# First version of a fused two-layer attention kernel (full spatial attention, then pooled non-local block) in raw Bass with split-float32r matmuls and hand-counted semaphores

A Trainium2 kernel in raw Bass, reviewed for correctness before it was run.

## The reference

~~~python
import numpy as np
import jax
import jax.numpy as jnp
def _softmax(x, axis=-1):
    return jax.nn.softmax(x, axis=axis)
def _gelu(x):
    return jax.nn.gelu(x, approximate=True)
def _silu(x):
    return jax.nn.silu(x)
def _sigmoid(x):
    return jax.nn.sigmoid(x)
def _layernorm(x, axis=-1, eps=1e-5):
    m = jnp.mean(x, axis=axis, keepdims=True)
    v = jnp.var(x, axis=axis, keepdims=True)
    return (x - m) / jnp.sqrt(v + eps)
def _scatter_add(tgt, idx, src, axis=0):
    return tgt.at[idx].add(src)
def _segment_sum(src, seg, n):
    return jax.ops.segment_sum(src, seg, n)
kernel_name = 'mk_conv_seq_d2_conv_nchw256_95fe4f'
def setup_inputs(seed: int = 0):
    np.random.seed(seed)
    _w = jnp.asarray
    def _rec_inputs():
        import jax
        import jax.numpy as jnp
        _gk = jax.random.key(seed)
        x = -0.0002928 + 1 * jax.random.normal(jax.random.fold_in(_gk, 1), (4, 256, 64, 64), jnp.float32)
        return x
    x = _rec_inputs()
    def _L0_conv_setup():
        import jax, jax.numpy as jnp
        import numpy as np
        B, C, H, W = (4, 256, 64, 64)
        CQK = C // 8
        key = jax.random.key(seed)
        ks = jax.random.split(key, 4)
        scale = 0.02
        x = jax.random.normal(ks[0], (B, C, H, W), dtype=jnp.float32)
        Wq = jax.random.normal(ks[1], (CQK, C), dtype=jnp.float32) * scale
        bq = jnp.zeros((CQK,), dtype=jnp.float32)
        Wk = jax.random.normal(ks[2], (CQK, C), dtype=jnp.float32) * scale
        bk = jnp.zeros((CQK,), dtype=jnp.float32)
        Wv = jax.random.normal(ks[3], (C, C), dtype=jnp.float32) * scale
        bv = jnp.zeros((C,), dtype=jnp.float32)
        gamma = jnp.ones((1,), dtype=jnp.float32)
        return {'x': x, 'Wq': Wq, 'bq': bq, 'Wk': Wk, 'bk': bk, 'Wv': Wv, 'bv': bv, 'gamma': gamma}
    _L0_conv_all = _L0_conv_setup()
    _L0_conv_in = {k: v for k, v in _L0_conv_all.items() if k in ('Wq', 'bq', 'Wk', 'bk', 'Wv', 'bv', 'gamma', )}
    del _L0_conv_all
    def _L1_conv_setup():
        import jax, jax.numpy as jnp
        import numpy as np
        B, C, H, W = (8, 256, 64, 64)
        def conv1x1(x, w, b):
            return jnp.einsum('oc,nchw->nohw', w, x) + b[None, :, None, None]
        def maxpool2(x):
            return jax.lax.reduce_window(x, -jnp.inf, jax.lax.max, (1, 1, 2, 2), (1, 1, 2, 2), 'VALID')
        key = jax.random.key(seed)
        ks = jax.random.split(key, 10)
        d = C // 8
        dv = C // 2
        s = 0.05
        return {'x': jax.random.normal(ks[0], (B, C, H, W), jnp.float32), 'theta_w': jax.random.normal(ks[1], (d, C), jnp.float32) * s, 'theta_b': jax.random.normal(ks[2], (d,), jnp.float32) * s, 'phi_w': jax.random.normal(ks[3], (d, C), jnp.float32) * s, 'phi_b': jax.random.normal(ks[4], (d,), jnp.float32) * s, 'g_w': jax.random.normal(ks[5], (dv, C), jnp.float32) * s, 'g_b': jax.random.normal(ks[6], (dv,), jnp.float32) * s, 'out_w': jax.random.normal(ks[7], (C, dv), jnp.float32) * s, 'out_b': jax.random.normal(ks[8], (C,), jnp.float32) * s, 'gamma': jnp.array([0.3], jnp.float32)}
    _L1_conv_all = _L1_conv_setup()
    _L1_conv_in = {k: v for k, v in _L1_conv_all.items() if k in ('theta_w', 'theta_b', 'phi_w', 'phi_b', 'g_w', 'g_b', 'out_w', 'out_b', 'gamma', )}
    del _L1_conv_all
    return {
        "x": x,
        "L0_conv_Wq": _L0_conv_in["Wq"],
        "L0_conv_bq": _L0_conv_in["bq"],
        "L0_conv_Wk": _L0_conv_in["Wk"],
        "L0_conv_bk": _L0_conv_in["bk"],
        "L0_conv_Wv": _L0_conv_in["Wv"],
        "L0_conv_bv": _L0_conv_in["bv"],
        "L0_conv_gamma": _L0_conv_in["gamma"],
        "L1_conv_theta_w": _L1_conv_in["theta_w"],
        "L1_conv_theta_b": _L1_conv_in["theta_b"],
        "L1_conv_phi_w": _L1_conv_in["phi_w"],
        "L1_conv_phi_b": _L1_conv_in["phi_b"],
        "L1_conv_g_w": _L1_conv_in["g_w"],
        "L1_conv_g_b": _L1_conv_in["g_b"],
        "L1_conv_out_w": _L1_conv_in["out_w"],
        "L1_conv_out_b": _L1_conv_in["out_b"],
        "L1_conv_gamma": _L1_conv_in["gamma"],
    }
def reference(x, L0_conv_Wq, L0_conv_bq, L0_conv_Wk, L0_conv_bk, L0_conv_Wv, L0_conv_bv, L0_conv_gamma, L1_conv_theta_w, L1_conv_theta_b, L1_conv_phi_w, L1_conv_phi_b, L1_conv_g_w, L1_conv_g_b, L1_conv_out_w, L1_conv_out_b, L1_conv_gamma):
    import jax
    import jax.numpy as jnp
    def _L0_conv_ref(x, Wq, bq, Wk, bk, Wv, bv, gamma):
        import jax, jax.numpy as jnp
        import numpy as np
        B, C, H, W = (4, 256, 64, 64)
        CQK = C // 8
        b, c, h, w = x.shape
        n = h * w
        xf = x.reshape(b, c, n)
        q = jnp.einsum('oc,bcn->bon', Wq, xf) + bq[:, None]
        k = jnp.einsum('oc,bcn->bon', Wk, xf) + bk[:, None]
        v = jnp.einsum('oc,bcn->bon', Wv, xf) + bv[:, None]
        scores = jnp.einsum('bci,bcj->bij', q, k)
        attn = jax.nn.softmax(scores, axis=1)
        out = gamma * jnp.einsum('bcn,bnm->bcm', v, attn) + xf
        return out.reshape(b, c, h, w)
    def _L1_conv_ref(x, theta_w, theta_b, phi_w, phi_b, g_w, g_b, out_w, out_b, gamma):
        import jax, jax.numpy as jnp
        import numpy as np
        B, C, H, W = (8, 256, 64, 64)
        def conv1x1(x, w, b):
            return jnp.einsum('oc,nchw->nohw', w, x) + b[None, :, None, None]
        def maxpool2(x):
            return jax.lax.reduce_window(x, -jnp.inf, jax.lax.max, (1, 1, 2, 2), (1, 1, 2, 2), 'VALID')
        n, c, h, w = x.shape
        N, M = (h * w, h // 2 * (w // 2))
        theta = conv1x1(x, theta_w, theta_b).reshape(n, c // 8, N).transpose(0, 2, 1)
        phi = maxpool2(conv1x1(x, phi_w, phi_b)).reshape(n, c // 8, M)
        energy = jnp.einsum('nid,ndj->nij', theta, phi)
        attention = jax.nn.softmax(energy, axis=-1)
        g = maxpool2(conv1x1(x, g_w, g_b)).reshape(n, c // 2, M)
        out = jnp.einsum('ncj,nij->nci', g, attention)
        out = out.reshape(n, c // 2, h, w)
        out = conv1x1(out, out_w, out_b)
        return gamma * out + x
    def _gn(v, G=32, eps=1e-5):
        B_, C_, H_, W_ = v.shape
        g = v.reshape(B_, G, C_ // G, H_, W_)
        m = jnp.mean(g, axis=(2, 3, 4), keepdims=True)
        s = jnp.var(g, axis=(2, 3, 4), keepdims=True)
        return ((g - m) / jnp.sqrt(s + eps)).reshape(v.shape)
    def _ln_c(v, eps=1e-6):
        m = jnp.mean(v, axis=1, keepdims=True)
        s = jnp.var(v, axis=1, keepdims=True)
        return (v - m) / jnp.sqrt(s + eps)
    def _ln_t(v, eps=1e-5):
        m = jnp.mean(v, axis=-1, keepdims=True)
        s = jnp.var(v, axis=-1, keepdims=True)
        return (v - m) / jnp.sqrt(s + eps)
    def _to_tokens(v):
        B_, C_, H_, W_ = v.shape
        return v.reshape(B_, C_, H_ * W_).transpose(0, 2, 1)
    def _from_tokens(t, like):
        B_, C_, H_, W_ = like.shape
        return t.transpose(0, 2, 1).reshape(B_, C_, H_, W_)
    x = _L0_conv_ref(x, L0_conv_Wq, L0_conv_bq, L0_conv_Wk, L0_conv_bk, L0_conv_Wv, L0_conv_bv, L0_conv_gamma)
    x = _L1_conv_ref(x, L1_conv_theta_w, L1_conv_theta_b, L1_conv_phi_w, L1_conv_phi_b, L1_conv_g_w, L1_conv_g_b, L1_conv_out_w, L1_conv_out_b, L1_conv_gamma)
    return x
_drawn_inputs = setup_inputs
def setup_inputs(seed=0):
    import zlib
    import numpy as np
    out = dict(_drawn_inputs(seed))
    spreads = {'L0_conv_bq': (0.0, 0.8), 'L0_conv_bk': (0.0, 0.8), 'L0_conv_bv': (0.0, 0.1)}
    factors = {'L0_conv_Wq': 4.597,
     'L0_conv_Wk': 4.713,
     'L0_conv_Wv': 4.238,
     'L1_conv_theta_b': 8.0,
     'L1_conv_phi_b': 8.0,
     'L1_conv_g_b': 6.535,
     'L1_conv_out_b': 3.998}
    for name, (base, spread) in spreads.items():
        noise = np.random.default_rng([zlib.crc32(name.encode()), seed]).standard_normal(out[name].shape)
        drawn = base * np.exp(spread * noise) if base else spread * noise
        out[name] = jnp.asarray(drawn.astype(out[name].dtype))
    for name, factor in factors.items():
        out[name] = (out[name] * factor).astype(out[name].dtype)
    return out
~~~

## The kernel

A first version; none has passed the check yet.

The kernel keeps one batch image resident in SBUF and runs both attention layers on it before storing, looping over four batches with hardware loops on every engine. In the projections, scores and value products, each float32 operand is split into a float32r high part and a float32r remainder, so three fast matmuls stand in for one full-precision product; for the scores, the three terms are stacked on 96 contraction rows, and the remaining rows carry the negated row maximum. Row maxima for a later query chunk, the normalisation of the previous chunk and the output projection go through one shared PSUM bank, numbered as a single sequence of jobs and interleaved with the score and value steps. All ordering uses monotonic semaphores whose targets are computed from batch, layer, chunk and step.

~~~python
from contextlib import ExitStack
import concourse.bass as bass
from concourse import mybir
B, C, N = 4, 256, 4096
P = 128
DK = C // 8
DV = C // 2
CT = C // P
R3 = 3 * DK
CH = 512
NCH = N // CH
SUBS = CH // P
IMG_W = 64
PW = IMG_W // 2
CHROWS = CH // IMG_W
KEYS = (N, N // 4)
KT = tuple(k // P for k in KEYS)
STEPS = tuple(t // 2 for t in KT)
DIST = (1, 2)
VT = (CT, 1)
NST = tuple(SUBS * k // CH for k in KEYS)
NEP = (2, 4)
WCOLS = 4 * R3 + C + DV
W_Q, W_K, W_V, W_PHI, W_TH, W_G = 0, R3, 2 * R3, 2 * R3 + C, 3 * R3 + C, 4 * R3 + C
COL_BQ, COL_BK, COL_BPHI, COL_BTH, COL_BV, COL_BG, COL_BO, COL_G0, COL_G1 = 0, 1, 2, 3, 4, 6, 7, 9, 10
NCOLS = 11
STEP_BATCH = NCH * sum(STEPS)
CHUNK_BATCH = 2 * NCH
AUX_CHUNK = tuple(NST[i] + 1 + NEP[i] for i in range(2))
AUX_BATCH = NCH * sum(AUX_CHUNK)
HI_CHUNK = (4, 3)
HI_BATCH = NCH * sum(HI_CHUNK)
CREDIT = 4
def step_no(l, b, n, s):
    return b * STEP_BATCH + (l * NCH * STEPS[0] + s) + n * STEPS[l]
def chunk_no(l, b, n):
    return b * CHUNK_BATCH + n + l * NCH
def aux_base(l, b, n):
    off = l * NCH * AUX_CHUNK[0] + DIST[l] * (NST[l] + 1)
    if isinstance(n, int) and n == 0:
        return b * AUX_BATCH + off
    off += NST[l] + 1
    full = NCH - 1 - DIST[l]
    if isinstance(n, int) and n > full + 1:
        return b * AUX_BATCH + (off + full * AUX_CHUNK[l] + (n - 1 - full) * NEP[l])
    return b * AUX_BATCH + off + (n - 1) * AUX_CHUNK[l]
def hi_no(l, b, c, k):
    return b * HI_BATCH + (l * NCH * HI_CHUNK[0] + k) + c * HI_CHUNK[l]
def schedule(l, kind):
    ep = [] if kind == "first" else [("D1", 0), ("D2", 0), ("Z", 0), ("Z", 1)][:NEP[l]]
    st = [] if kind == "last" else [("ST", k) for k in range(NST[l])]
    per = ([2, 2] + [3, 2, 2] * 4 + [0, 0]) if l == 0 else [2, 3, 3, 0]
    steps = []
    for s in range(STEPS[l]):
        jobs = [ep[s]] if s < len(ep) else []
        jobs += st[:per[s]]
        st = st[per[s]:]
        steps.append(jobs)
    if kind != "last":
        steps[STEPS[l] - (2 if l == 0 else 1)].append(("M", 0))
    assert not st
    return steps
def build(nc, x_d, w_d, wo_d, cols_d, y_d):
    f32, f32r = mybir.dt.float32, mybir.dt.float32r
    ALU, ACT, AX = mybir.AluOpType, mybir.ActivationFunctionType, mybir.AxisListType
    ds = bass.ds
    x_v = x_d.rearrange("b (t p) n -> p (b t) n", p=P)
    y_v = y_d.rearrange("b (t p) n -> p (b t) n", p=P)
    w_v = w_d.rearrange("(t p) m -> p t m", p=P)
    ctx = ExitStack()
    with ctx:
        def sb(name, shape, dt=f32):
            return ctx.enter_context(nc.sbuf_tensor(name, shape, dt))
        def pb(name, shape):
            return ctx.enter_context(nc.psum_tensor(name, shape, f32))
        def sem(name):
            return ctx.enter_context(nc.semaphore(name))
        x_sb = sb("x_sb", [P, CT, N])
        keys = sb("keys", [P, N], f32r)
        queries = sb("queries", [P, N], f32r)
        q_ahead = sb("q_ahead", [R3, CH], f32r)
        vh = sb("vh", [P, KT[0], C], f32r)
        vl = sb("vl", [P, KT[0], C], f32r)
        gh = sb("gh", [P, KT[1], DV], f32r)
        gl = sb("gl", [P, KT[1], DV], f32r)
        prob_sb = sb("prob", [P, 2, 2, CH])
        prob = [prob_sb[:, i, :, :] for i in range(2)]
        prob_h = [sb(f"prob_h{i}", [P, 2, CH], f32r) for i in range(2)]
        prob_l = [sb(f"prob_l{i}", [P, 2, CH], f32r) for i in range(2)]
        xh = [sb(f"xh{i}", [P, CT, CH], f32r) for i in range(2)]
        xl = [sb(f"xl{i}", [P, CT, CH], f32r) for i in range(2)]
        w_sb = prob_sb[:, :, :, :].rearrange("p i t c -> p (i t c)")[:, 0:CT * WCOLS].rearrange(
            "p (t m) -> p t m", t=CT)
        wh = sb("wh", [P, CT, WCOLS], f32r)
        wl = sb("wl", [P, CT, WCOLS], f32r)
        wo = sb("wo", [DV, C])
        cols = sb("cols", [P, NCOLS])
        gbv = sb("gbv", [P, CT])
        cb = sb("cb", [P, CT])
        ident = sb("ident", [P, P])
        ident_r = sb("ident_r", [P, P], f32r)
        ones = sb("ones", [P, P])
        mx = sb("mx", [P, SUBS, NCH])
        nm = sb("nm", [P, SUBS])
        nm_wide = sb("nm_wide", [P, SUBS, P], f32r)
        psums = sb("psums", [P, CH])
        rsum = sb("rsum", [P, SUBS])
        rdiag = sb("rdiag", [P, CH])
        osb = sb("osb", [P, CT, CH])
        gpool = sb("gpool", [P, P])
        ppool = sb("ppool", [R3, P])
        s_ps = [pb(f"s_ps{i}", [P, 2, CH]) for i in range(2)]
        o_ps = [pb(f"o_ps{i}", [P, CH]) for i in range(2)]
        aux = pb("aux", [P, CH])
        acc = pb("acc", [P, CH])
        pj = [s_ps[0][:, 0, :], s_ps[0][:, 1, :], s_ps[1][:, 0, :], s_ps[1][:, 1, :]]
        w_in, cols_in = sem("w_in"), sem("cols_in")
        x_in = [sem("x_in0"), sem("x_in1")]
        y_out = [sem("y_out0"), sem("y_out1")]
        ident_ready, consts_ready, w_ready, dve_setup = (
            sem("ident_ready"), sem("consts_ready"), sem("w_ready"), sem("dve_setup"))
        x_split = sem("x_split")
        pj_full = sem("pj_full")
        pj_drained = sem("pj_drained")
        hi_ready = sem("hi_ready")
        q_ahead_ready = sem("q_ahead_ready")
        s_full = sem("s_full")
        p_ready = sem("p_ready")
        ph_ready = sem("ph_ready")
        pl_ready = sem("pl_ready")
        av_h = sem("av_h")
        av_l = sem("av_l")
        acc_done = sem("acc_done")
        aux_full = sem("aux_full")
        aux_free = sem("aux_free")
        mx_chain = sem("mx_chain")
        nm_ready = sem("nm_ready")
        psums_ready = sem("psums_ready")
        rdiag_ready = sem("rdiag_ready")
        o_act, o_dve = sem("o_act"), sem("o_dve")
        norm_done = sem("norm_done")
        x1_ready = sem("x1_ready")
        y_ready = sem("y_ready")
        def chunk(n):
            return ds(n * CH, CH)
        def attend_loop(eng, l, body):
            body(0, "first")
            with eng.Fori(1, NCH - DIST[l]) as n:
                body(n, "mid")
            for n in range(NCH - DIST[l], NCH):
                body(n, "last")
        def first_jobs(l, b, n, kind):
            base, k, out = aux_base(l, b, n), 0, []
            for jobs in schedule(l, kind):
                out.append([(base + (k + i), name, arg) for i, (name, arg) in enumerate(jobs)])
                k += len(jobs)
            return out
        block = ctx.enter_context(nc.Block())
        @block.sync
        def _(sp):
            def load_x(b, c, par, before):
                if before is not None:
                    sp.wait_ge(x_in[par], before)
                sp.dma_start(x_sb[:, :, chunk(c)], x_v[:, ds(b * CT, CT), chunk(c)]).then_inc(x_in[par], 16)
            for c in range(NCH):
                load_x(0, c, c % 2, 16 * (c // 2) if c >= 2 else None)
            def store_y(b, c, par):
                sp.wait_ge(y_ready, (b * NCH + c) * CT + CT)
                sp.dma_start(y_v[:, ds(b * CT, CT), chunk(c)], x_sb[:, :, chunk(c)]).then_inc(y_out[par], 16)
            with sp.Fori(0, B - 1) as b:
                for c in range(NCH):
                    par, k = c % 2, c // 2
                    store_y(b, c, par)
                    stored = sp.snap(sp.to_reg(b * (16 * NCH // 2) + 16 * (k + 1)))
                    before = sp.snap(sp.to_reg(b * (16 * NCH // 2) + 16 * (NCH // 2 + k)))
                    sp.wait_ge(y_out[par], stored)
                    load_x(b + 1, c, par, before)
            for c in range(NCH):
                store_y(B - 1, c, c % 2)
            for par in range(2):
                sp.wait_ge(y_out[par], 16 * B * NCH // 2)
        @block.gpsimd
        def _(pool):
            nc.gpsimd.memset(ident[:, :], 0.0).then_inc(ident_ready, 1)
            nc.gpsimd.memset(ones[:, :], 1.0)
            nc.gpsimd.memset(nm_wide[:, :, :].bitcast(f32), 0.0)
            pool.wait_ge(ident_ready, 1)
            nc.gpsimd.affine_select(out=ident[:, :], in_=ident[:, :], compare_op=ALU.not_equal, fill=1.0,
                                    base=0, pattern=[[-1, P]], channel_multiplier=1).then_inc(consts_ready, 1)
            def wait_alone(sem_, value):
                value = pool.snap(pool.to_reg(value))
                pool.wait_ge(consts_ready, 1)
                pool.wait_ge(sem_, value)
            def split_x(l, b, c, par):
                pc = chunk_no(l, b, c)
                if l == 0:
                    pool.wait_ge(x_in[par], b * (16 * NCH // 2) + (c - par) * 8 + 16)
                else:
                    pool.wait_ge(x1_ready, b * NCH + c + 1)
                wait_alone(pj_full, 4 * pc)
                nc.gpsimd.tensor_copy(xh[par][:, :, :], x_sb[:, :, chunk(c)]).then_inc(x_split, 1)
                wait_alone(x_split, 2 * pc + 1)
                nc.gpsimd.tensor_tensor(out=xl[par][:, :, :], in0=x_sb[:, :, chunk(c)],
                                        in1=xh[par][:, :, :].bitcast(f32), op=ALU.subtract).then_inc(x_split, 1)
            def copy_q_ahead(n):
                return nc.gpsimd.tensor_copy(q_ahead[:, :], queries[0:R3, chunk(n)].bitcast(f32))
            def split_prob(g, wait_buffer):
                pool.wait_ge(ph_ready, g + 1)
                if wait_buffer:
                    pool.wait_ge(av_l, g - 1)
                i = par_of[0]
                nc.gpsimd.tensor_tensor(out=prob_l[i][:, :, :], in0=prob[i],
                                        in1=prob_h[i][:, :, :].bitcast(f32), op=ALU.subtract).then_inc(pl_ready, 1)
            par_of = [0]
            def attend(l, b):
                def body(n, kind):
                    if kind != "last":
                        wait_alone(aux_full, aux_base(l, b, n))
                        copy_q_ahead(n + DIST[l]).then_inc(q_ahead_ready, 1)
                    for s in range(STEPS[l]):
                        par_of[0] = s % 2
                        split_prob(step_no(l, b, n, s), kind != "first" or s >= 2)
                attend_loop(pool, l, body)
            with pool.Fori(0, B) as b:
                split_x(0, b, 0, 0)
                split_x(0, b, 1, 1)
                wait_alone(pj_drained, CREDIT + 4 * chunk_no(0, b, 0) + 2)
                copy_q_ahead(0).then_inc(q_ahead_ready, 1)
                with pool.Fori(1, NCH // 2) as cc:
                    for par in range(2):
                        split_x(0, b, cc * 2 + par, par)
                attend(0, b)
                with pool.Fori(0, NCH // 2) as cc:
                    for par in range(2):
                        split_x(1, b, cc * 2 + par, par)
                for n in range(DIST[1]):
                    if n == 0:
                        wait_alone(pj_drained, CREDIT + 4 * chunk_no(1, b, NCH))
                    else:
                        wait_alone(aux_full, aux_base(1, b, 0) - DIST[1] * (NST[1] + 1) + n * (NST[1] + 1))
                    copy_q_ahead(n).then_inc(q_ahead_ready, 1)
                attend(1, b)
        @block.scalar
        def _(act):
            act.dma_start(w_sb, w_v).then_inc(w_in, 16)
            act.dma_start(wo[:, :], wo_d).then_inc(cols_in, 16)
            act.dma_start(cols[:, :], cols_d).then_inc(cols_in, 16)
            act.wait_ge(cols_in, 32)
            def high(l, b, c):
                pc = chunk_no(l, b, c)
                def full(k):
                    act.wait_ge(pj_full, CREDIT + 4 * pc + (k + 1))
                def biased(dst, src, col):
                    nc.scalar.activation(dst, src, ACT.Identity, bias=cols[0:R3, col:col + 1]).then_inc(hi_ready, 1)
                if l == 0:
                    full(0)
                    biased(keys[0:R3, chunk(c)], pj[0][0:R3, :], COL_BQ)
                    full(1)
                    biased(queries[0:R3, chunk(c)], pj[1][0:R3, :], COL_BK)
                    for k in (2, 3):
                        full(k)
                        nc.scalar.activation(vh[:, ds(c * SUBS + 2 * (k - 2), 2), :],
                                             pj[k].rearrange("p (t m) -> p t m", t=2), ACT.Copy).then_inc(hi_ready, 1)
                else:
                    act.wait_ge(pj_drained, CREDIT + 4 * pc + 2)
                    biased(keys[0:R3, ds(c * P, P)], ppool[:, :], COL_BPHI)
                    full(2)
                    biased(queries[0:R3, chunk(c)], pj[1][0:R3, :], COL_BTH)
                    full(3)
                    nc.scalar.activation(gh[:, ds(c, 1), :].rearrange("p t m -> p (t m)"), pj[3][:, 0:P],
                                         ACT.Copy).then_inc(hi_ready, 1)
            def exps(g, i, wait_buffers):
                act.wait_ge(s_full, g + 1)
                if wait_buffers:
                    act.wait_ge(pl_ready, g - 1)
                    act.wait_ge(acc_done, 2 * g - 2)
                nc.scalar.activation(prob[i], s_ps[i][:, :, :], ACT.Exp).then_inc(p_ready, 1)
                if wait_buffers:
                    act.wait_ge(av_h, g - 1)
                nc.scalar.activation(prob_h[i][:, :, :], s_ps[i][:, :, :], ACT.Exp).then_inc(ph_ready, 1)
            def copy_o(l, b, n):
                act.wait_ge(av_l, step_no(l, b, n, 0))
                act.wait_ge(aux_free, aux_base(l, b, n))
                nc.scalar.activation(osb[:, 0, :], o_ps[0][:, :], ACT.Copy).then_inc(o_act, 1)
            def add_cb(b, n, a0):
                for ct in range(CT):
                    act.wait_ge(aux_free, a0 + (ct + 1))
                    nc.scalar.activation(x_sb[:, ct, chunk(n - 1)], x_sb[:, ct, chunk(n - 1)], ACT.Identity,
                                         bias=cb[:, ct:ct + 1]).then_inc(y_ready, 1)
            def attend(l, b):
                def body(n, kind):
                    jobs = first_jobs(l, b, n, kind)
                    for s in range(STEPS[l]):
                        if s == 1 and kind != "first":
                            copy_o(l, b, n)
                        exps(step_no(l, b, n, s), s % 2, kind != "first" or s >= 2)
                        for a, name, ct in jobs[s]:
                            if name == "Z":
                                act.wait_ge(aux_free, a + 1)
                                nc.scalar.activation(x_sb[:, ct, chunk(n - 1)], x_sb[:, ct, chunk(n - 1)],
                                                     ACT.Identity, bias=cb[:, ct:ct + 1]).then_inc(y_ready, 1)
                attend_loop(act, l, body)
                copy_o(l, b, NCH)
                if l == 1:
                    add_cb(b, NCH, aux_base(l, b, NCH) + 2)
            act.wait_ge(pj_drained, CREDIT)
            with act.Fori(0, B) as b:
                for l in range(2):
                    with act.Fori(0, NCH) as c:
                        high(l, b, c)
                    attend(l, b)
        @block.vector
        def _(dve):
            nc.vector.memset(keys[R3:P, :].bitcast(f32), 1.0)
            dve.wait_ge(w_in, 16)
            nc.vector.tensor_copy(wh[:, :, :], w_sb).then_inc(dve_setup, 1)
            dve.wait_ge(dve_setup, 1)
            nc.vector.tensor_tensor(out=wl[:, :, :], in0=w_sb, in1=wh[:, :, :].bitcast(f32),
                                    op=ALU.subtract).then_inc(w_ready, 1)
            dve.wait_ge(cols_in, 32)
            nc.vector.tensor_scalar(gbv[:, :], cols[:, COL_BV:COL_BV + CT], cols[:, COL_G0:COL_G0 + 1], None, ALU.mult)
            dve.wait_ge(consts_ready, 1)
            nc.vector.tensor_copy(ident_r[:, :], ident[:, :])
            dve.wait_ge(pj_full, CREDIT)
            nc.vector.tensor_tensor(out=cb[:, :], in0=cols[:, COL_BO:COL_BO + CT], in1=aux[:, 0:CT],
                                    op=ALU.add).then_inc(dve_setup, 1)
            dve.wait_ge(dve_setup, 2)
            nc.vector.tensor_scalar(cb[:, :], cb[:, :], cols[:, COL_G1:COL_G1 + 1], None,
                                    ALU.mult).then_inc(pj_drained, CREDIT)
            def st_drain(a, sub, c):
                dve.wait_ge(aux_full, a + 1)
                nc.vector.tensor_reduce(out=mx[:, sub, c], in_=aux[:, :], axis=AX.X, op=ALU.max).then_inc(aux_free, 1)
            def finish_max(l, a, target):
                dve.wait_ge(aux_free, a + 1)
                nc.vector.tensor_reduce(out=nm[:, :], in_=mx[:, :, 0:KEYS[l] // CH], axis=AX.X, op=ALU.max,
                                        negate=True).then_inc(mx_chain, 1)
                dve.wait_ge(mx_chain, 2 * target + 1)
                nc.vector.tensor_copy(nm_wide[:, :, R3], nm[:, :]).then_inc(mx_chain, 1)
                dve.wait_ge(mx_chain, 2 * target + 2)
                nc.vector.tensor_tensor(out=nm_wide[:, :, R3 + 1], in0=nm[:, :], in1=nm_wide[:, :, R3].bitcast(f32),
                                        op=ALU.subtract).then_inc(nm_ready, 1)
            def m_drain(a, n):
                dve.wait_ge(aux_full, a + 1)
                nc.vector.tensor_copy(queries[R3:P, chunk(n)], aux[R3:P, :]).then_inc(aux_free, 1)
            def low(dst, src, scalar, hi):
                if scalar is None:
                    return nc.vector.tensor_tensor(out=dst, in0=src, in1=hi.bitcast(f32), op=ALU.subtract)
                return nc.vector.scalar_tensor_tensor(out=dst, in0=src, scalar=scalar, in1=hi.bitcast(f32),
                                                      op0=ALU.add, op1=ALU.subtract)
            LK = slice(2 * DK, R3)
            LQ = slice(DK, 2 * DK)
            def project0(b, c, st):
                pc = chunk_no(0, b, c)
                a = b * AUX_BATCH + (c - 1) * SUBS
                for k in range(4):
                    dve.wait_ge(hi_ready, hi_no(0, b, c, k) + 1)
                    if k == 0:
                        ins = low(keys[LK, chunk(c)], pj[0][LK, :], cols[LK, COL_BQ:COL_BQ + 1], keys[LK, chunk(c)])
                    elif k == 1:
                        ins = low(queries[LQ, chunk(c)], pj[1][LQ, :], cols[LQ, COL_BK:COL_BK + 1],
                                  queries[LQ, chunk(c)])
                    else:
                        tiles = ds(c * SUBS + 2 * (k - 2), 2)
                        ins = low(vl[:, tiles, :], pj[k].rearrange("p (t m) -> p t m", t=2), None, vh[:, tiles, :])
                    ins.then_inc(pj_drained, 1)
                    if st:
                        st_drain(a + k, k, ds(c - 1, 1))
            def pool_max(dst, src):
                return nc.vector.tensor_reduce(
                    out=dst.rearrange("p (h w) -> p h w", w=PW),
                    in_=src.rearrange("p (h a w b) -> p h w a b", a=2, b=2, w=PW), axis=AX.XY, op=ALU.max)
            def project1(b, c):
                pc = chunk_no(1, b, c)
                dve.wait_ge(pj_drained, CREDIT + 4 * pc)
                dve.wait_ge(pj_full, CREDIT + 4 * pc + 1)
                pool_max(gpool[:, :], pj[2]).then_inc(pj_drained, 1)
                dve.wait_ge(pj_full, CREDIT + 4 * pc + 2)
                pool_max(ppool[:, :], pj[0][0:R3, :]).then_inc(pj_drained, 1)
                dve.wait_ge(hi_ready, hi_no(1, b, c, 0) + 1)
                low(keys[LK, ds(c * P, P)], ppool[LK, :], cols[LK, COL_BPHI:COL_BPHI + 1], keys[LK, ds(c * P, P)])
                dve.wait_ge(hi_ready, hi_no(1, b, c, 1) + 1)
                low(queries[LQ, chunk(c)], pj[1][LQ, :], cols[LQ, COL_BTH:COL_BTH + 1],
                    queries[LQ, chunk(c)]).then_inc(pj_drained, 1)
                dve.wait_ge(hi_ready, hi_no(1, b, c, 2) + 1)
                low(gl[:, ds(c, 1), :].rearrange("p t m -> p (t m)"), pj[3][:, 0:P], None,
                    gh[:, ds(c, 1), :].rearrange("p t m -> p (t m)")).then_inc(pj_drained, 1)
            def add_probs(g, s):
                i = s % 2
                dve.wait_ge(p_ready, g + 1)
                if s == 0:
                    nc.vector.tensor_copy(acc[:, :], prob[i][:, 0, :]).then_inc(acc_done, 1)
                else:
                    dve.wait_ge(acc_done, 2 * g)
                    nc.vector.tensor_tensor(out=acc[:, :], in0=prob[i][:, 0, :], in1=acc[:, :],
                                            op=ALU.add).then_inc(acc_done, 1)
                dve.wait_ge(acc_done, 2 * g + 1)
                nc.vector.tensor_tensor(out=acc[:, :], in0=prob[i][:, 1, :], in1=acc[:, :],
                                        op=ALU.add).then_inc(acc_done, 1)
            def drain(l, b, n, a, name, arg):
                if name == "ST":
                    st_drain(a, arg % SUBS, slice(arg // SUBS, arg // SUBS + 1))
                    if arg == NST[l] - 1:
                        finish_max(l, a, chunk_no(l, b, n + DIST[l]))
                elif name == "M":
                    m_drain(a, n + DIST[l])
                elif name == "D1":
                    dve.wait_ge(aux_full, a + 1)
                    nc.vector.reciprocal(rsum[:, :], aux[:, 0:SUBS]).then_inc(aux_free, 1)
                    dve.wait_ge(aux_free, a + 1)
                    for s in range(SUBS):
                        last = nc.vector.tensor_scalar(rdiag[:, s * P:(s + 1) * P], ident[:, :], rsum[:, s:s + 1],
                                                       None, ALU.mult)
                    last.then_inc(rdiag_ready, 1)
                elif name == "D2":
                    dve.wait_ge(aux_full, a + 1)
                    dve.wait_ge(o_act, chunk_no(l, b, n))
                    if l == 0:
                        nc.vector.scalar_tensor_tensor(out=osb[:, 0, :], in0=osb[:, 0, :],
                                                       scalar=cols[:, COL_G0:COL_G0 + 1], in1=aux[:, :],
                                                       op0=ALU.mult, op1=ALU.mult).then_inc(norm_done, 1)
                        nc.vector.scalar_tensor_tensor(out=osb[:, 1, :], in0=osb[:, 1, :],
                                                       scalar=cols[:, COL_G0:COL_G0 + 1], in1=aux[:, :],
                                                       op0=ALU.mult, op1=ALU.mult).then_inc(aux_free, 1)
                        dve.wait_ge(norm_done, b * NCH + n)
                        nc.vector.scalar_tensor_tensor(
                            out=x_sb[:, 0, chunk(n - 1)], in0=osb[:, 0, :], scalar=gbv[:, 0:1],
                            in1=x_sb[:, 0, chunk(n - 1)], op0=ALU.add, op1=ALU.add)
                        dve.wait_ge(aux_free, a + 1)
                        nc.vector.scalar_tensor_tensor(
                            out=x_sb[:, 1, chunk(n - 1)], in0=osb[:, 1, :], scalar=gbv[:, 1:2],
                            in1=x_sb[:, 1, chunk(n - 1)], op0=ALU.add, op1=ALU.add).then_inc(x1_ready, 1)
                    else:
                        nc.vector.tensor_tensor(out=osb[:, 1, :], in0=osb[:, 0, :], in1=aux[:, :],
                                                op=ALU.mult).then_inc(aux_free, 1)
                elif name == "Z":
                    dve.wait_ge(aux_full, a + 1)
                    nc.vector.scalar_tensor_tensor(out=x_sb[:, arg, chunk(n - 1)], in0=aux[:, :],
                                                   scalar=cols[:, COL_G1:COL_G1 + 1], in1=x_sb[:, arg, chunk(n - 1)],
                                                   op0=ALU.mult, op1=ALU.add).then_inc(aux_free, 1)
            def copy_o(b, n):
                dve.wait_ge(av_l, step_no(0, b, n, 0))
                nc.vector.tensor_copy(osb[:, 1, :], o_ps[1][:, :]).then_inc(o_dve, 1)
            def attend(l, b):
                def body(n, kind):
                    jobs = first_jobs(l, b, n, kind)
                    if l == 0 and kind != "first":
                        copy_o(b, n)
                    for s in range(STEPS[l]):
                        g = step_no(l, b, n, s)
                        for a, name, arg in jobs[s][:1]:
                            drain(l, b, n, a, name, arg)
                        add_probs(g, s)
                        for a, name, arg in jobs[s][1:]:
                            drain(l, b, n, a, name, arg)
                    dve.wait_ge(acc_done, 2 * step_no(l, b, n, STEPS[l]))
                    nc.vector.tensor_copy(psums[:, :], acc[:, :]).then_inc(psums_ready, 1)
                attend_loop(dve, l, body)
                if l == 0:
                    copy_o(b, NCH)
                a = aux_base(l, b, NCH)
                for k, (name, arg) in enumerate([("D1", 0), ("D2", 0), ("Z", 0), ("Z", 1)][:NEP[l]]):
                    drain(l, b, NCH, a + k, name, arg)
            with dve.Fori(0, B) as b:
                project0(b, 0, False)
                with dve.Fori(1, NCH) as c:
                    project0(b, c, True)
                a = b * AUX_BATCH
                for k in range(SUBS):
                    st_drain(a + ((NCH - 1) * SUBS + k), k, slice(NCH - 1, NCH))
                finish_max(0, a + (NST[0] - 1), chunk_no(0, b, 0))
                m_drain(a + NST[0], 0)
                attend(0, b)
                with dve.Fori(0, NCH) as c:
                    project1(b, c)
                a = b * AUX_BATCH + NCH * AUX_CHUNK[0]
                for n in range(DIST[1]):
                    for k in range(NST[1]):
                        st_drain(a + (n * (NST[1] + 1) + k), k % SUBS, slice(k // SUBS, k // SUBS + 1))
                    finish_max(1, a + (n * (NST[1] + 1) + NST[1] - 1), chunk_no(1, b, n))
                    m_drain(a + (n * (NST[1] + 1) + NST[1]), n)
                attend(1, b)
        @block.tensor
        def _(pe):
            mm = nc.tensor.matmul
            pe.wait_ge(cols_in, 32)
            for ct in range(CT):
                last = mm(aux[:, ct:ct + 1], wo[:, ct * P:(ct + 1) * P], cols[:, COL_BG:COL_BG + 1],
                          start=True, stop=True)
            last.then_inc(pj_full, CREDIT)
            pe.wait_ge(w_ready, 1)
            pe.wait_ge(pj_drained, CREDIT)
            def st_job(a, sub, c):
                pe.wait_ge(aux_free, a)
                mm(aux[:, :], q_ahead[:, sub * P:(sub + 1) * P], keys[0:R3, chunk(c)],
                   start=True, stop=True).then_inc(aux_full, 1)
            def m_job(a, target):
                pe.wait_ge(aux_free, a)
                pe.wait_ge(nm_ready, target + 1)
                for s in range(SUBS):
                    last = mm(aux[:, s * P:(s + 1) * P], nm_wide[:, s, :], ident_r[:, :], start=True, stop=True)
                last.then_inc(aux_full, 1)
            def conv(dst, w0, width, par, wait):
                first = True
                for kt in range(CT):
                    for w in (wh, wl):
                        mm(dst, w[:, kt, w0:w0 + width], xh[par][:, kt, :], start=first, stop=False)
                        first = False
                if wait is not None:
                    pe.wait_ge(x_split, wait)
                for kt in range(CT):
                    last = mm(dst, wh[:, kt, w0:w0 + width], xl[par][:, kt, :], start=False, stop=kt == CT - 1)
                return last
            def project0(b, c, par, st):
                pc = chunk_no(0, b, c)
                a = b * AUX_BATCH + (c - 1) * SUBS
                for k in range(4):
                    pe.wait_ge(pj_drained, 4 * pc + (k + 1))
                    if k == 0:
                        pe.wait_ge(x_split, 2 * pc + 1)
                        last = conv(pj[0][0:R3, :], W_Q, R3, par, 2 * pc + 2)
                    elif k == 1:
                        last = conv(pj[1][0:R3, :], W_K, R3, par, None)
                    else:
                        for t in range(2):
                            pos = slice((2 * (k - 2) + t) * P, (2 * (k - 2) + t + 1) * P)
                            dst = pj[k][:, t * C:(t + 1) * C]
                            first = True
                            for kt in range(CT):
                                for w in (wh, wl):
                                    mm(dst, xh[par][:, kt, pos], w[:, kt, W_V:W_V + C], start=first, stop=False)
                                    first = False
                            for kt in range(CT):
                                last = mm(dst, xl[par][:, kt, pos], wh[:, kt, W_V:W_V + C], start=False,
                                          stop=kt == CT - 1)
                    last.then_inc(pj_full, 1)
                    if st:
                        if k == 0:
                            pe.wait_ge(q_ahead_ready, chunk_no(0, b, 0) + 1)
                        st_job(a + k, k, c - 1)
            def project1(b, c, par):
                pc = chunk_no(1, b, c)
                for k, (bank, w0, width) in enumerate(((2, W_G, DV), (0, W_PHI, R3), (1, W_TH, R3))):
                    pe.wait_ge(pj_drained, 4 * pc + (k + 1))
                    if k == 0:
                        pe.wait_ge(x_split, 2 * pc + 1)
                    conv(pj[bank][0:width, :], w0, width, par, 2 * pc + 2 if k == 0 else None).then_inc(pj_full, 1)
                pe.wait_ge(pj_drained, 4 * pc + 4)
                pe.wait_ge(pj_drained, CREDIT + 4 * pc + 1)
                nc.tensor.transpose(pj[3][:, 0:P], gpool[:, :], ident[:, :]).then_inc(pj_full, 1)
            def scores(l, n, s):
                i = s % 2
                for t in range(2):
                    kt = 2 * s + t
                    last = mm(s_ps[i][:, t, :], keys[:, kt * P:(kt + 1) * P], queries[:, chunk(n)],
                              start=True, stop=True)
                last.then_inc(s_full, 1)
            def av(l, s, low):
                i = s % 2
                hi_t, lo_t = (vh, vl) if l == 0 else (gh, gl)
                for t in range(2):
                    kt = 2 * s + t
                    for ct in range(VT[l]):
                        cols_ = slice(ct * P, (ct + 1) * P)
                        if low:
                            last = mm(o_ps[ct][:, :], hi_t[:, kt, cols_], prob_l[i][:, t, :], start=False,
                                      stop=kt == KT[l] - 1)
                        else:
                            mm(o_ps[ct][:, :], hi_t[:, kt, cols_], prob_h[i][:, t, :], start=kt == 0, stop=False)
                            last = mm(o_ps[ct][:, :], lo_t[:, kt, cols_], prob_h[i][:, t, :], start=False, stop=False)
                last.then_inc(av_l if low else av_h, 1)
            def job(l, b, n, a, name, arg):
                if name == "ST":
                    if arg == 0:
                        pe.wait_ge(q_ahead_ready, chunk_no(l, b, n + DIST[l]) + 1)
                    st_job(a, arg % SUBS, arg // SUBS)
                elif name == "M":
                    m_job(a, chunk_no(l, b, n + DIST[l]))
                elif name == "D1":
                    pe.wait_ge(aux_free, a)
                    pe.wait_ge(psums_ready, chunk_no(l, b, n))
                    for s in range(SUBS):
                        last = mm(aux[:, s:s + 1], psums[:, s * P:(s + 1) * P], ones[:, 0:1], start=True, stop=True)
                    last.then_inc(aux_full, 1)
                elif name == "D2":
                    pe.wait_ge(aux_free, a)
                    pe.wait_ge(rdiag_ready, chunk_no(l, b, n))
                    mm(aux[:, :], ones[:, :], rdiag[:, :], start=True, stop=True).then_inc(aux_full, 1)
                elif name == "Z":
                    pe.wait_ge(aux_free, a)
                    mm(aux[:, :], wo[:, arg * P:(arg + 1) * P], osb[:, 1, :], start=True,
                       stop=True).then_inc(aux_full, 1)
            def attend(l, b):
                def body(n, kind):
                    jobs = first_jobs(l, b, n, kind)
                    for s in range(STEPS[l]):
                        g = step_no(l, b, n, s)
                        if s + 1 < STEPS[l]:
                            scores(l, n, s + 1)
                        elif not (isinstance(n, int) and n == NCH - 1):
                            pe.wait_ge(aux_free, aux_base(l, b, n + 1) if l == 0 else aux_base(l, b, n))
                            scores(l, n + 1, 0)
                        for j in jobs[s][:1]:
                            job(l, b, n, *j)
                        if s:
                            pe.wait_ge(pl_ready, g)
                            av(l, s - 1, True)
                        for j in jobs[s][1:2]:
                            job(l, b, n, *j)
                        if s == 0:
                            pe.wait_ge(o_act, chunk_no(l, b, n))
                            if l == 0:
                                pe.wait_ge(o_dve, b * NCH + n)
                        pe.wait_ge(ph_ready, g + 1)
                        av(l, s, False)
                        for j in jobs[s][2:]:
                            job(l, b, n, *j)
                    pe.wait_ge(pl_ready, step_no(l, b, n, STEPS[l]))
                    av(l, STEPS[l] - 1, True)
                pe.wait_ge(pj_drained, CREDIT + 4 * chunk_no(l, b, NCH))
                pe.wait_ge(aux_free, aux_base(l, b, 0))
                scores(l, 0, 0)
                attend_loop(pe, l, body)
                a = aux_base(l, b, NCH)
                for k, (name, arg) in enumerate([("D1", 0), ("D2", 0), ("Z", 0), ("Z", 1)][:NEP[l]]):
                    job(l, b, NCH, a + k, name, arg)
            with pe.Fori(0, B) as b:
                project0(b, 0, 0, False)
                project0(b, 1, 1, True)
                with pe.Fori(1, NCH // 2) as cc:
                    for par in range(2):
                        project0(b, cc * 2 + par, par, True)
                pe.wait_ge(pj_drained, CREDIT + 4 * chunk_no(0, b, NCH))
                a = b * AUX_BATCH
                for k in range(SUBS):
                    st_job(a + ((NCH - 1) * SUBS + k), k, NCH - 1)
                m_job(a + NST[0], chunk_no(0, b, 0))
                attend(0, b)
                with pe.Fori(0, NCH // 2) as cc:
                    for par in range(2):
                        project1(b, cc * 2 + par, par)
                a = b * AUX_BATCH + NCH * AUX_CHUNK[0]
                for n in range(DIST[1]):
                    pe.wait_ge(q_ahead_ready, chunk_no(1, b, n) + 1)
                    for k in range(NST[1]):
                        st_job(a + (n * (NST[1] + 1) + k), k % SUBS, k // SUBS)
                    m_job(a + (n * (NST[1] + 1) + NST[1]), chunk_no(1, b, n))
                attend(1, b)
def kernel(x, L0_conv_Wq, L0_conv_bq, L0_conv_Wk, L0_conv_bk, L0_conv_Wv, L0_conv_bv, L0_conv_gamma,
           L1_conv_theta_w, L1_conv_theta_b, L1_conv_phi_w, L1_conv_phi_b, L1_conv_g_w, L1_conv_g_b,
           L1_conv_out_w, L1_conv_out_b, L1_conv_gamma):
    import numpy as np
    import concourse.bacc as bacc
    from concourse.bass_utils import run_bass_kernel_spmd
    def thrice(w):
        return np.concatenate([np.asarray(w).T] * 3, axis=1)
    w = np.concatenate([thrice(L0_conv_Wq), thrice(L0_conv_Wk), np.asarray(L0_conv_Wv).T, thrice(L1_conv_phi_w),
                        thrice(L1_conv_theta_w), np.asarray(L1_conv_g_w).T], axis=1)
    cols = np.zeros((P, NCOLS), np.float32)
    for col, v in ((COL_BQ, L0_conv_bq), (COL_BK, L0_conv_bk), (COL_BPHI, L1_conv_phi_b), (COL_BTH, L1_conv_theta_b)):
        cols[:R3, col] = np.concatenate([np.asarray(v)] * 3)
    cols[:, COL_BV:COL_BV + CT] = np.asarray(L0_conv_bv).reshape(CT, P).T
    cols[:, COL_BG] = np.asarray(L1_conv_g_b)
    cols[:, COL_BO:COL_BO + CT] = np.asarray(L1_conv_out_b).reshape(CT, P).T
    cols[:, COL_G0] = np.broadcast_to(np.asarray(L0_conv_gamma), (P,))
    cols[:, COL_G1] = np.broadcast_to(np.asarray(L1_conv_gamma), (P,))
    arrays = {
        "x": np.ascontiguousarray(np.asarray(x).reshape(B, C, N)),
        "w_in": np.ascontiguousarray(w),
        "w_out": np.ascontiguousarray(np.asarray(L1_conv_out_w).T),
        "columns": cols,
    }
    f32 = mybir.dt.float32
    nc = bacc.Bacc("TRN2", target_bir_lowering=False, num_devices=1)
    ins = [nc.dram_tensor(k, a.shape, f32, kind="ExternalInput").ap() for k, a in arrays.items()]
    y = nc.dram_tensor("y", (B, C, N), f32, kind="ExternalOutput").ap()
    build(nc, *ins, y)
    r = run_bass_kernel_spmd(nc, [arrays], core_ids=[0])
    return r.results[0]["y"].reshape(B, C, IMG_W, IMG_W)
~~~

## The check

The check is the build for the chip, then a run in the instruction-level simulator with its race detector on. The run must end, and the outputs must be finite and agree with the reference within bounds. The ways it can end:

A. it passes
B. a data race: two accesses to the same memory (SBUF, PSUM or DRAM) that nothing orders, a PSUM bank conflict among them
C. a semaphore race: a wait that different increments can meet, or an increment or clear that is not ordered with a wait and can change what the wait sees
D. deadlock or hang: instructions wait on each other for ever, whether the build finds the cycle, the simulator stops, or the run times out
E. NaN or inf turns up in an output or on the way
F. wrong values: finite, but they differ from the reference by more than the check allows
G. a read of memory that was never written or still holds another tile's data, or an access out of bounds
H. the build refuses the kernel: no space, an operand or instruction that the hardware rules do not allow, or a check of the builder such as low-precision accumulation
I. the chip stops the program with an error

## The review, before the run

**Space.** The SBUF tensors total about 208,700 bytes per partition, against about 208 KiB usable (224 KiB less the 16 KiB descriptor scratch, per the Trainium skill's SBUF page). `w_sb` needs 1536 of the 2048 floats in `prob_sb`. PSUM is exactly eight banks: 4 for `s_ps`, 2 for `o_ps`, then `aux` and `acc`.

**The aux sequence (highest risk).**
- Layer 0 runs 33 + 33 + 6·35 + 2 + 2 = 280 jobs, which is 8·35. Layer 1 runs 18 + 9 + 5·13 + 2·4 + 4 = 104, which is 8·13.
- `aux_base` gives 276 and 278 for layer 0 at n = 7 and 8. It gives 372, 376 and 380 for layer 1 at n = 6, 7 and 8. All match.
- Each job waits `aux_free >= a` on PE and `aux_full >= a + 1` on DVE, and every drain adds exactly one to `aux_free`. PE and DVE therefore alternate on the bank.
- PE and DVE walk `jobs[s]` in the same order.

**osb reuse.** At the layer 0 tail, `copy_o(l, b, NCH)` waits for `av_l` and, on DVE's side, only for `aux_free` 278. D2 raises that before its untagged add reads `osb[:, 0, :]`. ACT has by then passed `acc_done >= 2 * g - 2` for step 15, which DVE reaches only after that add. The hazard is closed.

**Score banks.** `scores(s+1)` overwrites the buffer of step s-1. PE has already passed `pe.wait_ge(ph_ready, g + 1)` for that step, so both Exp reads are done. The aliased `pj` banks are guarded by `pj_drained` on entry to attention and by the final `pl_ready` wait on exit.

**Probability buffers.** ACT waits for `pl_ready` g-1, `acc_done` 2g-2 and `av_h` g-1. Pool waits for `av_l` g-1. Each names the end of step g-2. The skipped waits at the first two steps of a layer are covered through `s_full`, since PE has finished the previous attention and its D1 job.

**o_ps.** PE waits for `o_act`, and in layer 0 also `o_dve`, before the new `start`. The two copies read different banks.

**Projection.**
- Both layers give four `pj_full` and four `pj_drained` per chunk after the credit of 4. Layer 1's bank order 2, 0, 1, 3 matches its drain order.
- `hi_ready` gives 4 and 3 per chunk, matching `HI_CHUNK`.
- `split_x` waits `4 * pc`, which means chunk pc-2, the same parity, is finished.

**q_ahead.** There are 8 copies per layer. Each waits until all earlier ST jobs are full, and PE waits for `chunk_no + 1`.

**x_sb and DMA.** The `x_in` targets rise by 16 per chunk of one parity. A reload waits for its own store through `stored`. The last batch's stores share a semaphore, but only the full total of 256 is awaited.

**Same-engine reads after writes.** `acc`, `nm`, `nm_wide`, `rsum`, `osb` and `xh` each have a wait. `gbv` and `ident_r` are covered by the later `dve_setup` and `pj_drained` increments.

**Deadlock.** PE blocks on `o_act` at step 0. ACT reaches `copy_o` after Exp of step 0, whose scores were issued in the previous body. The D2, Z and M waits also depend only on earlier work. No cycle was found.

**Initialisation and layout.** Key rows 96–127 are ones. Query rows 96–127 come from `m_drain`, with zeros beyond the two maximum rows. Pooling maps 8×64 to 4×32 in key order. Softmax over keys, the folded biases and both gammas match the reference.

**Numerics.** Hi·hi, hi·lo and lo·hi are all present, and the maximum is subtracted before Exp. Row sums use the float32 probabilities.

**Least trusted.** The builder's view of unusual forms deserves the least trust: `keys[R3:P, :].bitcast(f32)` memset as float32 and read as float32r, `then_inc(pj_full, CREDIT)` adding 4 from a compute instruction, and a four-free-dimension `AX.XY` reduce. The values are right in each case (1.0 and 0.0 are exact), and nothing in the code contradicts them.

Chances: A 62%, B 9%, C 4%, D 6%, E 1%, F 5%, G 2%, H 10%, I 1%.

Forecast: A

## The result

The version passed the check.

## Why

The run ended with no race report and with values inside the bounds. What follows is the reading of the code that fits that result. No variant with a line removed is shown, so every slip below is not run.

**The shared bank `aux`.** Every job has one number. PE waits `pe.wait_ge(aux_free, a)`, DVE waits `dve.wait_ge(aux_full, a + 1)`, and each side adds one per job. The numbers must therefore be dense.
- Layer 0 uses 33 + 33 + 210 + 2 + 2 = 280 and layer 1 uses 18 + 9 + 65 + 8 + 4 = 104, which together make `AUX_BATCH` = 384.
- The branch `n > full + 1` gives 278 for layer 0 at n = 8. The mid formula would give 66 + 7·35 = 311. PE would then wait for 311 when 278 drains exist, and the run would hang.
- The setup product for `cb` also uses `aux`, outside the numbering. `pe.wait_ge(pj_drained, CREDIT)` keeps the first numbered job behind its read.

**Banks shared by projections and scores.** `pj` is a view of `s_ps`.
- `CREDIT` makes the wait `4 * pc + (k + 1)` mean that drain k of the previous chunk is done. Layer 1 fills banks 2, 0, 1, 3 and DVE drains them in that order. A fill order that differed from the drain order could let a matmul start over an unread bank.
- Attention starts only after `CREDIT + 4 * chunk_no(l, b, NCH)`. The next projection follows PE's last `pl_ready` wait, by which time both Exp reads have finished.
- ACT and DVE both read some `pj` banks. The `hi_ready` wait on DVE keeps the two readers apart.

**`osb` in layer 0.** D2 raises `aux_free` before its last two adds, one of which reads `osb[:, 0, :]` and carries no increment. In mid bodies, later ST drains on DVE follow those adds. In body 7, D2 is the last aux job, so `aux_free` alone would not protect the tail `copy_o`. ACT has already passed `acc_done >= 2 * g - 2` for step 15, which needs DVE's sums through step 13. D2 is drained before the sum of step 1. Moving D2 late in that body could expose the read.

**Probability buffers.** Exp waits on `pl_ready`, `acc_done` and `av_h` for step g - 2, and Pool waits on `av_l`. The two first steps of a layer skip these waits. They are covered by `s_full`, because PE raises it only after the previous attention, whose tail D1 job waits for `psums_ready` and so for DVE's last sums.

**Accumulation groups.** The Trainium skill's PSUM page states that a first matmul clears the status bits of its whole bank in the quadrants it writes. In `project0`, each value bank holds two groups, but the t = 0 group finishes before t = 1 starts. D1 and M put several starts in one bank, each a single matmul. Interleaving the two value groups over `kt` would have lost partial sums.

**Values.** Keys hold [hi, hi, lo] and queries [hi, lo, hi], so 96 rows give three of the four split products. Rows 96 and 97 carry the negated maximum and its remainder against ones. `keys` comes from Wq, which matches the reference's softmax over axis 1.

The evidence does not settle how much error margin remains, how much the dropped lo·lo terms cost, or whether any wait is redundant.

## On a chip

A simulator pass leaves open whether the chip's Exp and float32r rounding stay within the same bounds. The Trainium skill's ScalarE page measures Exp up to 165 units in the last place from exact on [1,2); for float32r rounding nothing is shown. Speed is also not shown.

## The review in hindsight

The forecast of A was right. The deciding step was the count of the shared-bank jobs: "Layer 0 runs 33 + 33 + 6·35 + 2 + 2 = 280 jobs", checked against `aux_base` at the last chunks. That closes the place where a hang was easiest to write.

The `osb` paragraph was the other strong step. It saw that D2 raises `aux_free` before its untagged add and found the order in another semaphore, `acc_done`, instead of stopping at the first suspicion.

Three small gaps remain. The review did not treat the setup use of `aux` for `cb`, which lies outside the numbered sequence and is held by `pe.wait_ge(pj_drained, CREDIT)`. Its line that each `q_ahead` copy waits until all earlier ST jobs are full is loose for the first copy of a layer. That copy waits on `pj_drained`, and the earlier ST jobs are covered because PE had to pass them before projecting. The numerics paragraph named the three products without estimating the dropped one.

## What to carry to other kernels

When jobs share one bank under a single running number, add up the jobs of every loop phase and compare the sum with the closed formula at first, middle, last and tail trips. When an instruction raises a semaphore before the last read of a buffer, find which later increment the next writer waits on, and check the shortest phase separately. Where several accumulation groups that each begin with `start=True` share a PSUM bank in the same quadrants, check that each finishes before the next one starts.
